# A change to a kernel

A Trainium2 kernel in raw Bass. Each change is traced through the code before it is run; then its result is given, and at the end why.

## The inputs

From the reference program:

~~~python
kernel_name = 'mk_adj_preln_d1_adj_r2_001c57'
_drawn_inputs = setup_inputs
def setup_inputs(seed: int=0):
    np.random.seed(seed)
    _w = jnp.asarray
    def _rec_inputs():
        import jax
        import jax.numpy as jnp
        _gk = jax.random.key(seed)
        x = 7.22e-05 + 1 * jax.random.normal(jax.random.fold_in(_gk, 1), (32, 256, 1024), jnp.float32)
        _a = jax.random.bernoulli(jax.random.fold_in(_gk, 2), 0.03125, (256, 256))
        _a = jnp.logical_or(_a, jnp.swapaxes(_a, -1, -2))
        _a = jnp.logical_or(_a, jnp.eye(256, dtype=bool))
        _af = _a.astype(jnp.float32)
        _af = _af * jax.random.uniform(jax.random.fold_in(_gk, 3), (256, 256), jnp.float32, 0.05, 0.0885215)
        adj = _af
        return (x, adj)
    x, adj = _rec_inputs()
    def _L0_gnn_setup():
        import jax, jax.numpy as jnp
        import numpy as np
        B, S, N = (8, 256, 1024)
        HID = 256
        K = 8
        def _construct_adj(x, k):
            Bn, Sn, Nn = x.shape
            fv = x.mean(axis=1)
            nf = fv / jnp.linalg.norm(fv, axis=1, keepdims=True)
            sim = nf[:, :, None] * nf[:, None, :]
            kk = min(k, Nn - 1)
            _, idx = jax.lax.top_k(sim, kk + 1)
            idx = idx[..., 1:]
            b_ix = jnp.arange(Bn)[:, None, None]
            r_ix = jnp.arange(Nn)[None, :, None]
            adj = jnp.zeros((Bn, Nn, Nn), x.dtype).at[b_ix, r_ix, idx].set(1.0)
            adj = jnp.maximum(adj, jnp.swapaxes(adj, 1, 2))
            d = jnp.arange(Nn)
            adj = adj.at[:, d, d].set(1.0)
            return adj
        def _gc(x, adj, W, b):
            deg = adj.sum(axis=2, keepdims=True)
            deg = jnp.where(deg == 0, jnp.ones_like(deg), deg)
            h = x @ W.T + b
            return jnp.einsum('bij,bjh->bih', adj / deg, h)
        key = jax.random.key(seed)
        k0, k1, k2 = jax.random.split(key, 3)
        x = jax.random.normal(k0, (B, S, N), jnp.float32)
        W1 = jax.random.normal(k1, (HID, S), jnp.float32) * 0.02
        b1 = jnp.zeros((HID,), jnp.float32)
        W2 = jax.random.normal(k2, (S, HID), jnp.float32) * 0.02
        b2 = jnp.zeros((S,), jnp.float32)
        return {'x': x, 'W1': W1, 'b1': b1, 'W2': W2, 'b2': b2}
    _L0_gnn_all = _L0_gnn_setup()
    _L0_gnn_in = {k: v for k, v in _L0_gnn_all.items() if k in ('b1', 'b2')}
    del _L0_gnn_all
    return {'x': x, 'adj': adj, 'L0_gnn_b1': _L0_gnn_in['b1'], 'L0_gnn_b2': _L0_gnn_in['b2']}
def setup_inputs(seed=0):
    import zlib
    import numpy as np
    out = dict(_drawn_inputs(seed))
    spreads = {'L0_gnn_b1': (0.0, 0.341), 'L0_gnn_b2': (0.0, 0.1)}
    factors = {}
    for name, (base, spread) in spreads.items():
        noise = np.random.default_rng([zlib.crc32(name.encode()), seed]).standard_normal(out[name].shape)
        drawn = base * np.exp(spread * noise) if base else spread * noise
        out[name] = jnp.asarray(drawn.astype(out[name].dtype))
    for name, factor in factors.items():
        out[name] = (out[name] * factor).astype(out[name].dtype)
    return out
~~~

## The kernel

This version passes the check below. Parts that the changes do not touch are left out, as marked.

~~~python
from contextlib import ExitStack
import numpy as np
import concourse.bass as bass
from concourse import mybir
F32 = mybir.dt.float32
F32R = mybir.dt.float32r
BF16 = mybir.dt.bfloat16
ALU = mybir.AluOpType
ACT = mybir.ActivationFunctionType
AX_X = mybir.AxisListType.X
P = 128
KF = 2
N = 1024
H = 512
G = 4
RING = 8
LEAD = 6
K_TOP = 8
NCLS = 8
T_MARK = -1e-30
M_MARK = -4.0
PAST = -5.0
BIG = -(2.0 ** 120)
C_COMMON, C_STATIC = 4, 6
D0 = float(K_TOP + 1)
def class_tables():
    bits = [(c & 1, 1 - (c >> 2), (c >> 1) & 1) for c in range(NCLS)]
    pick = np.array([[(1 - zc) * ms + zc * es for _, ms, es in bits] for zc, _, _ in bits], np.float32)
    adj = np.maximum(pick, pick.T)
    own = 1.0 - np.diag(adj)
    return adj, own
COLS = {}
def constants():
    adj, own = class_tables()
# ... lines 35 to 42 stand in the diff
        ("own", np.tile(own[None], (P, 1))),
        ("adj_common", np.tile(adj[None, :, C_COMMON] * D0, (P, 1))),
        ("adj_static", np.tile(adj[None, :, C_STATIC], (P, 1))),
# ... lines 46 to 52 stand in the diff
        COLS[name] = (at, at + a.shape[1])
        at += a.shape[1]
    small = np.concatenate([a for _, a in parts], 1).astype(np.float32)
    mask = np.zeros((P, G, P), np.float32)
    spread = np.zeros((P, G + 1, P), np.float32)
    for j in range(G):
        for c in range(NCLS):
            if c not in (C_COMMON, C_STATIC):
# ... lines 61 to 67 stand in the diff
    LOOPS = NB // RING - 1
    S_WID, T_WID = small.shape[1], staged.shape[1]
    with ExitStack() as ctx:
        def sb(name, shape, dt=F32):
            return ctx.enter_context(nc.sbuf_tensor(name, shape, dt))
        def pb(name, shape, dt=F32):
            return ctx.enter_context(nc.psum_tensor(name, shape, dt))
        def sem(name):
            return ctx.enter_context(nc.semaphore(name))
        xb = sb("xb", [P, RING, KF, N])
        hb = sb("hb", [P, RING, KF, N])
        h_hi = sb("h_hi", [P, KF, N], F32R)
        h_lo = sb("h_lo", [P, KF, N], F32R)
        r = sb("r", [P, KF, N])
# ... lines 82 to 97 stand in the diff
        stats = sb("stats", [P, KF, 2, 6])
        mv = sb("mv", [P, KF, 2])
        std = sb("std", [P, KF])
        rstd = sb("rstd", [P, 2, KF])
        nmean = sb("nmean", [P, 2, KF])
        h_tot = sb("h_tot", [P, RING, KF])
        h_top = sb("h_top", [P, 2, KF])
        h_sta = sb("h_sta", [P, 2, KF])
        best = sb("best", [G, 8])
        first = sb("first", [G, 8])
        cnt = sb("cnt", [P, 1])
        cnt_d = sb("cnt_d", [P, G * NCLS])
        cnt_b = sb("cnt_b", [P, G, NCLS])
        mix = sb("mix", [P, 2, G, NCLS, NCLS])
        deg = sb("deg", [P, G, NCLS])
        rdeg = sb("rdeg", [P, 2, G, NCLS])
        rdeg2 = sb("rdeg2", [P, 2, G])
        src1 = sb("src1", [P, KF, NCLS])
        pre = sb("pre", [P, KF, NCLS])
        src2 = sb("src2", [P, 2, KF, NCLS])
        beta = sb("beta", [P, 2, KF, 2])
# ... lines 119 to 132 stand in the diff
        x_loaded = [sem(f"x_loaded{i}") for i in range(RING)]
        x_stored = [sem(f"x_stored{i}") for i in range(RING)]
        consts_loaded = sem("consts_loaded")
        zeroed = sem("zeroed")
        consts_ready = sem("consts_ready")
        stats_ready = sem("stats_ready")
        std_ready = sem("std_ready")
# ... lines 140 to 154 stand in the diff
        sums_ready = sem("sums_ready")
        src1_ready = sem("src1_ready")
        x1_done = sem("x1_done")
        beta_ready = sem("beta_ready")
        hhi_ready = sem("hhi_ready")
        hlo_ready = sem("hlo_ready")
# ... lines 161 to 167 stand in the diff
        l2_done = sem("l2_done")
        out_ready = sem("out_ready")
        dve_stats = sem("dve_stats")
        dve_rstd = sem("dve_rstd")
        dve_top = sem("dve_top")
        dve_pre = sem("dve_pre")
# ... lines 174 to 179 stand in the diff
        dve_init = sem("dve_init")
        block = ctx.enter_context(nc.Block())
        def slots(eng, slot):
            if LOOPS > 1:
                with eng.Fori(0, LOOPS, 1) as it:
                    for j in range(RING):
# ... lines 186 to 192 left out
        def at(it, j, per, k):
            return it * (RING * per) + (per * j + k)
        def at_group(it, j, per, k):
            return it * (RING // G * per) + (per * (j // G) + k)
        @block.sync
        def _(sp):
            sp.dma_start(xb[:, 0], x[0].rearrange("(k p) n -> p k n", p=P)).then_inc(x_loaded[0], 16)
            sp.dma_start(cst[:], small).then_inc(consts_loaded, 16)
            sp.dma_start(r[:].rearrange("p k n -> p (k n)")[:, 0:T_WID], staged).then_inc(consts_loaded, 16)
# ... lines 202 to 204 left out
            for b in range(1, RING):
                sp.dma_start(xb[:, b], x[b].rearrange("(k p) n -> p k n", p=P)).then_inc(x_loaded[b], 16)
            x_all = x.rearrange("b (k p) n -> p b k n", p=P)
            out_all = out.rearrange("b (k p) n -> p b k n", p=P)
            def slot(it, j, last):
                b = it * RING + j
                sp.wait_ge(out_ready, at(it, j, 4, 8))
# ... lines 212 to 214 left out
                if not last:
                    sp.wait_ge(x_stored[j], it * 16 + 16)
                    nb = it * RING + (j + RING)
                    nxt = x_all[:, nb:nb + 1] if isinstance(nb, int) else x_all[:, bass.ds(nb, 1)]
                    sp.dma_start(xb[:, j:j + 1], nxt).then_inc(x_loaded[j], 16)
            slots(sp, slot)
            for j in range(RING):
# ... lines 222 to 238 stand in the diff
                nc.scalar.activation(h_hi[:, :, n], hb[:, a, :, n], ACT.Copy).then_inc(hhi_ready, 1)
            def relu(it, j, half, m):
                u = 2 * half + m
                par = j % 2
                act.wait_ge(l1_done, at(it, j, 4, u + 1))
                if u == 0:
                    act.wait_ge(beta_ready, at(it, j, 1, 1))
                com = dict(bias=beta[:, par, m, 0:1], scale=1.0 / (D0 * D0))
                if half == 0:
                    nc.scalar.activation(r[:, m, K_TOP + 1:H], ps[u][:, K_TOP + 1:H], ACT.Relu,
                                         accum_out=acc[:, m, 0:1], **com)
                    nc.scalar.activation(r[:, m, 0:1], ps[u][:, 0:1], ACT.Relu,
                                         accum_out=acc[:, m, 1:2], **com)
                    last = nc.scalar.activation(
                        r[:, m, 1:K_TOP + 1], ps[u][:, 1:K_TOP + 1], ACT.Relu, bias=beta[:, par, m, 1:2],
                        scale=rdeg2[:, (j // G) % 2, j % G:j % G + 1],
                        accum_out=src2[:, par, m, C_STATIC:C_STATIC + 1])
                else:
# ... lines 257 to 285 stand in the diff
        @block.gpsimd
        def _(pool):
            def sum_chunks(it, j, k):
# ... lines 289 to 296 stand in the diff
                pool.wait_ge(hhi_ready, at(it, j, 2, 2 * k + half + 1))
                nc.gpsimd.tensor_tensor(h_lo[:, :, n], hb[:, a, :, n], h_hi[:, :, n].bitcast(F32),
                                        ALU.subtract).then_inc(hlo_ready, 1)
            def sources(it, j, k):
                t = j + k
                a, par, gp, g = t % RING, t % 2, (t // G) % 2, t % G
                rd = rdeg[:, gp, g]
                pool.wait_ge(sums_ready, at(it, j, 1, k + 1))
                if t % G == 0:
                    pool.wait_ge(deg_ready, at_group(it, t, 1, 1))
                for c, sums in ((slice(0, 4), h_tot[:, a]), (slice(4, 8, 2), h_top[:, par]),
                                (slice(5, 8, 2), h_sta[:, par])):
                    n = len(range(*c.indices(NCLS)))
                    last = nc.gpsimd.tensor_tensor(
                        src1[:, :, c], rd[:, c].unsqueeze(1).broadcast_to([P, KF, n]),
                        sums.unsqueeze(2).broadcast_to([P, KF, n]), ALU.mult)
                last.then_inc(src1_ready, 1)
            def tables(it, j, k):
# ... lines 315 to 325 stand in the diff
                                      c_("adj_common").unsqueeze(1).broadcast_to([P, G, NCLS]))
                nc.gpsimd.tensor_tensor(
                    mx[:, :, :, C_STATIC], c_("adj_static").unsqueeze(1).broadcast_to([P, G, NCLS]),
                    deg[:, :, C_STATIC].unsqueeze(2).broadcast_to([P, G, NCLS]),
                    ALU.mult).then_inc(pool_group, 1)
                pool.wait_ge(pool_group, at_group(it, t, 2, 1))
                nc.gpsimd.tensor_tensor(
                    mx, mx, c_("keep_own").rearrange("p (c s) -> p c s", c=NCLS).unsqueeze(1).broadcast_to(shape),
                    ALU.add).then_inc(pool_group, 1)
                pool.wait_ge(pool_group, at_group(it, t, 2, 2))
                nc.gpsimd.tensor_tensor(
                    mx, mx, rdeg[:, gp].unsqueeze(3).broadcast_to(shape), ALU.mult).then_inc(mix_ready, 1)
            pool.wait_ge(consts_ready, 1)
            for a in range(LEAD):
                sum_chunks(0, 0, a)
# ... lines 341 to 373 stand in the diff
                pe.wait_ge(code_ready, at_group(it, t, 1, 1))
                for half in range(2):
# ... lines 376 to 381 stand in the diff
                t = j + k
                if t % G == 0:
                    pe.wait_ge(cnt_copied, at_group(it, t, 1, 1))
                for half in range(2):
                    n = slice(half * H, half * H + H)
                    last = nc.tensor.matmul(ps_c[:, n], spread[:, t % G], code[:, n], start=True, stop=True)
                last.then_inc(cls_done, 1)
            def class_values(it, j, k):
                pe.wait_ge(src1_ready, at(it, j, 1, k + 1))
                pe.wait_ge(sums_ready, at(it, j, 1, k + 1))
                for m in range(KF):
                    for kf in range(KF):
# ... lines 394 to 456 stand in the diff
            def hold(s, value):
                dve.wait_ge(s, value)
                nc.vector.memset(cell[:], 0.0)
            def moments(it, j, k):
                a = (j + k) % RING
                q = (j + k) // RING
                dve.wait_ge(x_loaded[a], it * 16 + 16 * (q + 1))
                for kf in range(KF):
                    for half in range(2):
                        last = nc.vector.bn_stats(stats[:, kf, half], xb[:, a, kf, half * H:half * H + H])
                last.then_inc(dve_stats, 1)
                hold(dve_stats, at(it, j, 1, k + 1))
                for kf in range(KF):
                    last = nc.vector.bn_aggr(mv[:, kf], stats[:, kf].rearrange("p a b -> p (a b)"))
                last.then_inc(stats_ready, 1)
            def scales(it, j, k):
                a = (j + k) % RING
                dve.wait_ge(std_ready, at(it, j, 1, k + 1))
                nc.vector.reciprocal(rstd[:, a % 2], std[:]).then_inc(dve_rstd, 1)
                dve.wait_ge(dve_rstd, at(it, j, 1, k + 1))
                nc.vector.scalar_tensor_tensor(nmean[:, a % 2], mv[:, :, 0], -1.0, rstd[:, a % 2],
                                               ALU.mult, ALU.mult).then_inc(norm_ready, 1)
            def node_sums(it, j, k):
                t = j + k
                a, par = t % RING, t % 2
                dve.wait_ge(h_ready, at(it, j, 1, k + 1))
                nc.vector.tensor_reduce(h_sta[:, par], hb[:, a, :, 1:K_TOP + 1], AX_X, ALU.add)
                dve.wait_ge(cls_done, at(it, j, 1, k + 1))
# ... lines 485 to 492 stand in the diff
                par, gp, g = t % 2, (t // G) % 2, t % G
                dve.wait_ge(x1_done, at(it, j, 1, k + 1))
                nc.vector.tensor_tensor(pre[:], X1, bias1[:].unsqueeze(2).broadcast_to([P, KF, NCLS]),
                                        ALU.add).then_inc(dve_pre, 1)
                dve.wait_ge(dve_pre, at(it, j, 1, k + 1))
                nc.vector.tensor_scalar(src2[:, par], pre[:], 0.0, None, ALU.max)
                nc.vector.tensor_tensor(
                    beta[:, par], pre[:, :, C_COMMON:NCLS:2],
                    rdeg[:, gp, g, C_COMMON:NCLS:2].unsqueeze(1).broadcast_to([P, KF, 2]),
                    ALU.mult).then_inc(beta_ready, 1)
            def split_r(it, j, half):
# ... lines 504 to 510 stand in the diff
                nc.vector.tensor_reduce(src2[:, par, :, C_COMMON], acc[:], AX_X, ALU.add).then_inc(dve_acc, 1)
                if g == 0:
                    dve.wait_ge(mix_ready, at_group(it, j, 1, 1))
                dve.wait_ge(dve_acc, at(it, j, 1, 1))
                for kf in range(KF):
                    last = nc.vector.tensor_tensor(
                        prod[:, kf], src2[:, par, kf].unsqueeze(1).broadcast_to([P, NCLS, NCLS]),
# ... lines 518 to 531 stand in the diff
                    half, m = divmod(u, 2)
                    n = slice(half * H, half * H + H)
# ... lines 534 to 563 stand in the diff
                nc.vector.tensor_scalar(onehot[:, gp], ps_c[:], c_("cls"), None, ALU.is_equal, ALU.add,
# ... lines 565 to 596 stand in the diff
            node_sums(0, 0, 0)
            class_biases(0, 0, 0)
# ... lines 599 to 620 stand in the diff
    from concourse.bass_utils import run_bass_kernel_spmd
    small, staged = constants()
    arrays = {
        "x": np.ascontiguousarray(x),
        "w_t": np.ascontiguousarray(np.asarray(adj).T),
        "b1": np.ascontiguousarray(np.asarray(L0_gnn_b1).reshape(KF, P).T),
# ... lines 627 to 631 left out
    ins = [nc.dram_tensor(name, a.shape, F32, kind="ExternalInput").ap() for name, a in arrays.items()]
# ... lines 633 to 636 left out
~~~

## The check

Each version is built for the chip and then run in the instruction-level simulator with its race detector on. The run must end, and the outputs must be finite and agree with the reference within bounds. A version can fail by a data race, a semaphore race, a deadlock, NaN or inf, wrong values, a read of memory that it has not written, or a refusal by the build. The simulator fills memory that was never written with NaN and refuses most reads of bytes that still belong to an earlier tile.

## Change 1, to the kernel above

~~~diff
--- before.py
+++ after.py
@@ -35,8 +35,9 @@
     keep_own = np.diag(np.where(np.isin(np.arange(NCLS), (C_COMMON, C_STATIC)), 0.0, own))
     row = np.arange(P) % 32
     parts = [
-        ("cls", np.where(row < 16, row % 8, -1.0)[:, None]),
-        ("lo", np.where((row >= 8) & (row < 16), -1.0, 0.0)[:, None]),
+        ("cls", np.where(row < 24, row % 8, -1.0)[:, None]),
+        ("less_hi", np.where((row >= 8) & (row < 24), -1.0, 0.0)[:, None]),
+        ("less_mid", np.where((row >= 16) & (row < 24), -1.0, 0.0)[:, None]),
         ("eps", np.full((P, 1), 1e-5)),
         ("adj", np.tile(adj.reshape(1, -1), (P, 1))),
         ("keep_own", np.tile(keep_own.reshape(1, -1), (P, 1))),
@@ -46,7 +47,6 @@
         ("pick_n", np.array([[float(p % 32 < NCLS and (p // 32) * NCLS + p % 32 == q) for q in range(G * NCLS)]
                              for p in range(P)])),
         ("ones", np.ones((P, P))),
-        ("col", np.tile((np.arange(2 * P - 1) == P - 1)[None], (P, 1))),
     ]
     at = 0
     for name, a in parts:
@@ -61,7 +61,8 @@
                 mask[32 * j + c, j] = BIG
         spread[j, j] = 1.0
         spread[j, G, 32 * j:32 * j + 32] = 1.0
-    staged = np.concatenate([mask.reshape(P, -1), spread.reshape(P, -1)], 1)
+    col = np.tile((np.arange(P + G - 1) == G - 1)[None], (P, 1)).astype(np.float32)
+    staged = np.concatenate([mask.reshape(P, -1), spread.reshape(P, -1), col], 1)
     return small, staged
 def build(nc, x, w_t, b1, b2, small, staged, out):
     NB = x.shape[0]
@@ -82,16 +83,18 @@
         r_hi = sb("r_hi", [P, KF, N], F32R)
         r_lo = sb("r_lo", [P, KF, N], F32R)
         hsum = sb("hsum", [P, N])
+        hsum_hi = sb("hsum_hi", [P, N], F32R)
+        hsum_lo = sb("hsum_lo", [P, N], F32R)
+        col = sb("col", [P, P + G - 1], F32R)
         fv = sb("fv", [G, N + 8])
         code = sb("code", [P, N], BF16)
-        onehot = sb("onehot", [P, 2, N], F32R)
-        junk = sb("junk", [P, N], BF16)
+        onehot = sb("onehot", [P, 2, N], BF16)
         cell = sb("cell", [1, 1])
         w = sb("w", [P, KF, KF * P])
         w_hi = sb("w_hi", [P, KF, KF * P], F32R)
         w_lo = sb("w_lo", [P, KF, KF * P], F32R)
         cst = sb("cst", [P, S_WID])
-        mask = sb("mask", [P, G, P], F32R)
+        mask = sb("mask", [P, G, P], BF16)
         spread = sb("spread", [P, G + 1, P], BF16)
         bias1 = sb("bias1", [P, KF])
         bias2 = sb("bias2", [P, KF])
@@ -119,14 +122,16 @@
         acc = sb("acc", [P, KF, 3])
         prod = sb("prod", [P, KF, NCLS, NCLS])
         src3 = sb("src3", [P, KF, 96 + P])
-        v_hi = sb("v_hi", [P, KF * P], F32R)
-        tab = sb("tab", [P, KF * P], F32R)
+        v_hi = sb("v_hi", [P, KF * P], BF16)
+        v_rest = sb("v_rest", [P, KF * P])
+        tab = sb("tab", [P, KF * P], BF16)
         ps = [pb(f"ps{u}", [P, H]) for u in range(4)]
         ps_fv = pb("ps_fv", [P, N])
         ps_c = pb("ps_c", [P, N])
         V2 = ps_c[:, 0:KF * P]
         X1 = ps_c[:, KF * P:KF * P + KF * NCLS].rearrange("p (m c) -> p m c", m=KF)
         NBC = ps_c[:, H - G * NCLS:H]
+        junk = r_hi[:, :, H:N]
         def c_(name):
             a, b = COLS[name]
             return cst[:, a:b]
@@ -140,15 +145,17 @@
         norm_ready = sem("norm_ready")
         h_ready = sem("h_ready")
         hsum_ready = sem("hsum_ready")
+        hshi_ready = sem("hshi_ready")
+        hslo_ready = sem("hslo_ready")
         fv_done = sem("fv_done")
         fv_copied = sem("fv_copied")
+        zero_ready = sem("zero_ready")
         code_ready = sem("code_ready")
         spread_done = sem("spread_done")
         onehot_ready = sem("onehot_ready")
         cntd_ready = sem("cntd_ready")
         cnt_done = sem("cnt_done")
         cnt_copied = sem("cnt_copied")
-        mixn_ready = sem("mixn_ready")
         deg_ready = sem("deg_ready")
         mix_ready = sem("mix_ready")
         cls_done = sem("cls_done")
@@ -161,7 +168,7 @@
         l1_done = sem("l1_done")
         r_ready = sem("r_ready")
         rhi_ready = sem("rhi_ready")
-        rlo_ready = sem("rlo_ready")
+        rlo_ready = [sem("rlo_ready0"), sem("rlo_ready1")]
         src3_ready = sem("src3_ready")
         v2_done = sem("v2_done")
         tab_ready = sem("tab_ready")
@@ -174,6 +181,8 @@
         dve_acc = sem("dve_acc")
         dve_prod = sem("dve_prod")
         dve_vhi = sem("dve_vhi")
+        dve_rest = sem("dve_rest")
+        dve_mid = sem("dve_mid")
         dve_deg = sem("dve_deg")
         dve_group = sem("dve_group")
         pool_group = sem("pool_group")
@@ -222,17 +231,27 @@
                 sp.wait_ge(x_stored[j], 16 * (NB // RING))
         @block.scalar
         def _(act):
-            def normalise(it, j, k):
-                a = (j + k) % RING
+            def root(it, j, k):
                 act.wait_ge(stats_ready, at(it, j, 1, k + 1))
                 nc.scalar.activation(std[:], mv[:, :, 1], ACT.Sqrt,
                                      bias=c_("eps")).then_inc(std_ready, 1)
-                act.wait_ge(norm_ready, at(it, j, 1, k + 1))
-                for kf in range(KF):
-                    last = nc.scalar.activation(
-                        hb[:, a, kf], xb[:, a, kf], ACT.Relu, bias=nmean[:, a % 2, kf:kf + 1],
-                        scale=rstd[:, a % 2, kf:kf + 1], accum_out=h_tot[:, a, kf:kf + 1])
-                last.then_inc(h_ready, 1)
+            def normalise(it, j, k, kf):
+                a = (j + k) % RING
+                if kf == 0:
+                    act.wait_ge(norm_ready, at(it, j, 1, k + 1))
+                last = nc.scalar.activation(
+                    hb[:, a, kf], xb[:, a, kf], ACT.Relu, bias=nmean[:, a % 2, kf:kf + 1],
+                    scale=rstd[:, a % 2, kf:kf + 1], accum_out=h_tot[:, a, kf:kf + 1])
+                if kf == KF - 1:
+                    last.then_inc(h_ready, 1)
+            def split_sum(it, j, k):
+                act.wait_ge(hsum_ready, at(it, j, 1, k + 1))
+                if not (isinstance(it, int) and it == 0 and j + k == 0):
+                    act.wait_ge(fv_done, at(it, j, 1, k))
+                nc.scalar.activation(hsum_hi[:], hsum[:], ACT.Copy).then_inc(hshi_ready, 1)
+            def take_sums(it, j, k):
+                act.wait_ge(fv_done, at(it, j, 1, k + G))
+                nc.scalar.activation(fv[:, 0:N], ps_fv[0:G], ACT.Copy).then_inc(fv_copied, 1)
             def split_h(it, j, k, half):
                 a = (j + k) % RING
                 n = slice(half * H, half * H + H)
@@ -257,29 +276,45 @@
                     last = nc.scalar.activation(r[:, m, H:N], ps[u][:], ACT.Relu,
                                                 accum_out=acc[:, m, 2:3], **com)
                 last.then_inc(r_ready, 1)
-            def split_r(it, j, half):
+            def split_r(it, j, half, more):
                 act.wait_ge(r_ready, at(it, j, 4, 2 * half + 2))
+                if half == 1 and more:
+                    act.wait_ge(sums_ready, at(it, j, 1, 2))
                 n = slice(half * H, half * H + H)
                 nc.scalar.activation(r_hi[:, :, n], r[:, :, n], ACT.Copy).then_inc(rhi_ready, 1)
             act.wait_ge(consts_ready, 1)
             for a in range(LEAD):
-                normalise(0, 0, a)
+                root(0, 0, a)
+                normalise(0, 0, a, 0)
+                normalise(0, 0, a, 1)
                 if a == 0:
                     act.wait_ge(h_ready, 1)
                     split_h(0, 0, 0, 0)
                     split_h(0, 0, 0, 1)
+                split_sum(0, 0, a)
+                if a == G - 1:
+                    take_sums(0, 0, 0)
             def slot(it, j, last):
+                more = not (last and j == RING - 1)
+                ahead = not (last and j >= RING - LEAD)
+                if j % G == 2 and not (last and j >= G):
+                    take_sums(it, j, 2)
+                if ahead:
+                    root(it, j, LEAD)
                 relu(it, j, 0, 0)
+                if ahead:
+                    normalise(it, j, LEAD, 0)
                 relu(it, j, 0, 1)
-                split_r(it, j, 0)
+                split_r(it, j, 0, more)
                 relu(it, j, 1, 0)
+                if ahead:
+                    normalise(it, j, LEAD, 1)
                 relu(it, j, 1, 1)
-                split_r(it, j, 1)
-                more = not (last and j == RING - 1)
+                split_r(it, j, 1, more)
                 if more:
                     split_h(it, j, 1, 0)
-                if not (last and j >= RING - LEAD):
-                    normalise(it, j, LEAD)
+                if ahead:
+                    split_sum(it, j, LEAD)
                 if more:
                     split_h(it, j, 1, 1)
             slots(act, slot)
@@ -289,8 +324,17 @@
                 a = (j + k) % RING
                 pool.wait_ge(h_ready, at(it, j, 1, k + 1))
                 if not (isinstance(it, int) and it == 0 and j + k == 0):
-                    pool.wait_ge(fv_done, at(it, j, 1, k))
+                    pool.wait_ge(hslo_ready, at(it, j, 1, k))
                 nc.gpsimd.tensor_tensor(hsum[:], hb[:, a, 0], hb[:, a, 1], ALU.add).then_inc(hsum_ready, 1)
+            def split_sum(it, j, k):
+                pool.wait_ge(hshi_ready, at(it, j, 1, k + 1))
+                nc.gpsimd.tensor_tensor(hsum_lo[:], hsum[:], hsum_hi[:].bitcast(F32),
+                                        ALU.subtract).then_inc(hslo_ready, 1)
+            def split_r(it, j, half):
+                n = slice(half * H, half * H + H)
+                pool.wait_ge(rhi_ready, at(it, j, 2, half + 1))
+                nc.gpsimd.tensor_tensor(r_lo[:, :, n], r[:, :, n], r_hi[:, :, n].bitcast(F32),
+                                        ALU.subtract).then_inc(rlo_ready[half], 1)
             def split_h(it, j, k, half):
                 a = (j + k) % RING
                 n = slice(half * H, half * H + H)
@@ -315,11 +359,7 @@
                 t = j + k
                 gp = (t // G) % 2
                 mx = mix[:, gp]
-                pool.wait_ge(cnt_copied, at_group(it, t, 1, 1))
                 shape = [P, G, NCLS, NCLS]
-                nc.gpsimd.tensor_tensor(
-                    mx, c_("adj").rearrange("p (c s) -> p c s", c=NCLS).unsqueeze(1).broadcast_to(shape),
-                    cnt_b[:].unsqueeze(2).broadcast_to(shape), ALU.mult).then_inc(mixn_ready, 1)
                 pool.wait_ge(deg_ready, at_group(it, t, 1, 1))
                 nc.gpsimd.tensor_tensor(rdeg2[:, gp], rdeg[:, gp, :, C_STATIC], rdeg[:, gp, :, C_STATIC], ALU.mult)
                 nc.gpsimd.tensor_copy(mx[:, :, :, C_COMMON],
@@ -341,33 +381,40 @@
                 if a == 0:
                     split_h(0, 0, 0, 0)
                     split_h(0, 0, 0, 1)
-                if a == G - 1:
-                    tables(0, 0, 0)
+                split_sum(0, 0, a)
+            tables(0, 0, 0)
             sources(0, 0, 0)
             def slot(it, j, last):
                 more = not (last and j == RING - 1)
+                ahead = not (last and j >= RING - LEAD)
+                split_r(it, j, 0)
+                if j % G == G - 1 and not (last and j >= G):
+                    tables(it, j, 1)
                 if more:
                     sources(it, j, 1)
+                if ahead:
+                    sum_chunks(it, j, LEAD)
+                if more:
                     split_h(it, j, 1, 0)
+                if ahead:
+                    split_sum(it, j, LEAD)
+                if more:
                     split_h(it, j, 1, 1)
-                if not (last and j >= RING - LEAD):
-                    sum_chunks(it, j, LEAD)
-                if j % G == 2 and not (last and j >= G):
-                    tables(it, j, 2)
             slots(pool, slot)
         @block.tensor
         def _(pe):
             def column_sums(it, j, k):
                 t = j + k
-                pe.wait_ge(hsum_ready, at(it, j, 1, k + 1))
+                pe.wait_ge(hslo_ready, at(it, j, 1, k + 1))
                 if t % G == 0 and not (isinstance(it, int) and it == 0 and t == 0):
-                    pe.wait_ge(fv_copied, at_group(it, t, 1, 0))
-                a, _ = COLS["col"]
-                col = cst[:, a + P - 1 - t % G:a + 2 * P - 1 - t % G]
+                    pe.wait_ge(zero_ready, at_group(it, t, 1, 0))
+                row = col[:, G - 1 - t % G:G - 1 - t % G + P]
                 for half in range(2):
                     n = slice(half * H, half * H + H)
-                    last = nc.tensor.matmul(ps_fv[:, n], col, hsum[:, n], start=(t % G == 0),
-                                            stop=(t % G == G - 1), skip_group_check=True)
+                    for part in (hsum_hi, hsum_lo):
+                        last = nc.tensor.matmul(
+                            ps_fv[:, n], row, part[:, n], start=(t % G == 0 and part is hsum_hi),
+                            stop=(t % G == G - 1 and part is hsum_lo), skip_group_check=True)
                 last.then_inc(fv_done, 1)
             def spread_group(it, j, k):
                 t = j + k
@@ -376,6 +423,8 @@
                     n = slice(half * H, half * H + H)
                     last = nc.tensor.matmul(ps_c[:, n], spread[:, G], code[:, n], start=True, stop=True)
                 last.then_inc(spread_done, 1)
+            def spread_counts(it, j, k):
+                t = j + k
                 pe.wait_ge(cntd_ready, at_group(it, t, 1, 1))
                 nc.tensor.matmul(NBC, c_("ones"), cnt_d[:], start=True, stop=True).then_inc(cnt_done, 1)
             def spread_batch(it, j, k):
@@ -394,63 +443,75 @@
                         last = nc.tensor.matmul(X1[:, m], w[:, kf, m * P:m * P + P], src1[:, kf],
                                                 start=(kf == 0), stop=(kf == KF - 1))
                 last.then_inc(x1_done, 1)
-            def product(u, hi, lo, last_of_group):
-                half, m = divmod(u, 2)
-                n, mm = slice(half * H, half * H + H), slice(m * P, m * P + P)
+            def product(half, hi, lo, lo_ready, between=None):
+                n = slice(half * H, half * H + H)
+                for part in range(2):
+                    if part:
+                        if between is not None:
+                            between()
+                        pe.wait_ge(*lo_ready)
+                    for m in range(KF):
+                        mm = slice(m * P, m * P + P)
+                        for kf in range(KF):
+                            for wt, mov in (((w_hi, lo),) if part else ((w_hi, hi), (w_lo, hi))):
+                                nc.tensor.matmul(ps[2 * half + m][:], wt[:, kf, mm], mov[:, kf, n],
+                                                 start=(part == 0 and kf == 0 and wt is w_hi), stop=False,
+                                                 skip_group_check=True)
+            def layer1(it, j, half):
+                n = slice(half * H, half * H + H)
+                pe.wait_ge(hhi_ready, at(it, j, 2, half + 1))
+                pe.wait_ge(out_ready, at(it, j, 4, 2 * half + 2))
+                product(half, h_hi, h_lo, (hlo_ready, at(it, j, 2, half + 1)))
+                for m in range(KF):
+                    nc.tensor.matmul(ps[2 * half + m][:], mask[:, j % G], onehot[:, (j // G) % 2, n],
+                                     start=False, stop=True, skip_group_check=True).then_inc(l1_done, 1)
+            def layer2(it, j, half):
+                pe.wait_ge(rhi_ready, at(it, j, 2, half + 1))
+                product(half, r_hi, r_lo, (rlo_ready[half], at(it, j, 1, 1)),
+                        (lambda: class_terms(it, j)) if half == 1 else None)
+            def class_terms(it, j):
+                pe.wait_ge(src3_ready, at(it, j, 1, 1))
+                a = 96 - 32 * (j % G)
                 for kf in range(KF):
-                    for i, (wt, mov) in enumerate(((w_hi, hi), (w_hi, lo), (w_lo, hi))):
-                        nc.tensor.matmul(ps[u][:], wt[:, kf, mm], mov[:, kf, n],
-                                         start=(kf == 0 and i == 0), stop=False)
-            def layer1(it, j):
-                for u in range(4):
-                    half, m = divmod(u, 2)
-                    n = slice(half * H, half * H + H)
-                    if m == 0:
-                        pe.wait_ge(hlo_ready, at(it, j, 2, half + 1))
-                    pe.wait_ge(out_ready, at(it, j, 4, u + 1))
-                    product(u, h_hi, h_lo, False)
-                    nc.tensor.matmul(ps[u][:], mask[:, j % G], onehot[:, (j // G) % 2, n],
-                                     start=False, stop=True).then_inc(l1_done, 1)
-            def layer2(it, j):
-                for u in range(4):
-                    half, m = divmod(u, 2)
-                    if m == 0:
-                        pe.wait_ge(rlo_ready, at(it, j, 2, half + 1))
-                    product(u, r_hi, r_lo, False)
-                    if u == 2:
-                        pe.wait_ge(src3_ready, at(it, j, 1, 1))
-                        a = 96 - 32 * (j % G)
-                        for kf in range(KF):
-                            last = nc.tensor.matmul(V2, src3[:, kf, a:a + P], w[:, kf],
-                                                    start=(kf == 0), stop=(kf == KF - 1))
-                        last.then_inc(v2_done, 1)
+                    last = nc.tensor.matmul(V2, src3[:, kf, a:a + P], w[:, kf],
+                                            start=(kf == 0), stop=(kf == KF - 1))
+                last.then_inc(v2_done, 1)
+            def add_terms(it, j):
                 pe.wait_ge(tab_ready, at(it, j, 1, 1))
                 for u in range(4):
                     half, m = divmod(u, 2)
                     n = slice(half * H, half * H + H)
                     nc.tensor.matmul(ps[u][:], tab[:, m * P:m * P + P], onehot[:, (j // G) % 2, n],
-                                     start=False, stop=True).then_inc(l2_done, 1)
+                                     start=False, stop=True, skip_group_check=True).then_inc(l2_done, 1)
             pe.wait_ge(consts_ready, 1)
             for a in range(G):
                 column_sums(0, 0, a)
             spread_group(0, 0, 0)
+            column_sums(0, 0, G)
+            spread_counts(0, 0, 0)
             spread_batch(0, 0, 0)
-            for a in range(G, LEAD):
-                column_sums(0, 0, a)
             class_values(0, 0, 0)
             def slot(it, j, last):
                 more = not (last and j == RING - 1)
+                grouped = j % G == G - 1 and not (last and j >= G)
+                if not (last and j >= RING - LEAD + 1):
+                    column_sums(it, j, LEAD - 1)
+                layer1(it, j, 0)
                 if more:
                     pe.wait_ge(beta_ready, at(it, j, 1, 1))
+                    if grouped:
+                        spread_group(it, j, 1)
+                    else:
+                        spread_batch(it, j, 1)
+                layer1(it, j, 1)
+                if grouped:
+                    spread_counts(it, j, 1)
                     spread_batch(it, j, 1)
-                layer1(it, j)
+                layer2(it, j, 0)
                 if more:
                     class_values(it, j, 1)
-                layer2(it, j)
-                if not (last and j >= RING - LEAD):
-                    column_sums(it, j, LEAD)
-                if j % G == 2 and not (last and j >= G):
-                    spread_group(it, j, 2)
+                layer2(it, j, 1)
+                add_terms(it, j)
             slots(pe, slot)
         @block.vector
         def _(dve):
@@ -485,8 +546,10 @@
                 for kf in range(KF):
                     if kf > 0:
                         dve.wait_ge(dve_top, at(it, j, 1, k + 1))
-                    last = nc.vector.scalar_tensor_tensor(junk[:], ps_c[:], 4.0, hb[:, a, kf], ALU.is_lt,
-                                                          ALU.mult, accum_out=h_top[:, par, kf:kf + 1])
+                    last = nc.vector.scalar_tensor_tensor(
+                        junk, ps_c[:].rearrange("p (h n) -> p h n", h=2), 4.0,
+                        hb[:, a, kf].rearrange("p (h n) -> p h n", h=2), ALU.is_lt, ALU.mult,
+                        accum_out=h_top[:, par, kf:kf + 1])
                     last.then_inc(dve_top if kf == 0 else sums_ready, 1)
             def class_biases(it, j, k):
                 t = j + k
@@ -504,7 +567,7 @@
                 n = slice(half * H, half * H + H)
                 dve.wait_ge(rhi_ready, at(it, j, 2, half + 1))
                 nc.vector.tensor_tensor(r_lo[:, :, n], r[:, :, n], r_hi[:, :, n].bitcast(F32),
-                                        ALU.subtract).then_inc(rlo_ready, 1)
+                                        ALU.subtract).then_inc(rlo_ready[half], 1)
             def class_terms(it, j):
                 par, gp, g = j % 2, (j // G) % 2, j % G
                 dve.wait_ge(r_ready, at(it, j, 4, 4))
@@ -518,14 +581,19 @@
                         mix[:, gp, g], ALU.mult)
                 last.then_inc(dve_prod, 1)
                 dve.wait_ge(dve_prod, at(it, j, 1, 1))
-                for dup in range(2):
+                for dup in range(3):
                     last = nc.vector.tensor_reduce(src3[:, :, 96 + 8 * dup:104 + 8 * dup], prod[:], AX_X, ALU.add)
                 last.then_inc(src3_ready, 1)
             def table(it, j):
                 dve.wait_ge(v2_done, at(it, j, 1, 1))
                 nc.vector.tensor_copy(v_hi[:], V2).then_inc(dve_vhi, 1)
                 dve.wait_ge(dve_vhi, at(it, j, 1, 1))
-                nc.vector.scalar_tensor_tensor(tab[:], v_hi[:].bitcast(F32), c_("lo"), V2,
+                nc.vector.scalar_tensor_tensor(v_rest[:], v_hi[:], c_("less_hi"), V2,
+                                               ALU.mult, ALU.add).then_inc(dve_rest, 1)
+                dve.wait_ge(dve_rest, at(it, j, 1, 1))
+                nc.vector.tensor_copy(v_hi[:], v_rest[:]).then_inc(dve_mid, 1)
+                dve.wait_ge(dve_mid, at(it, j, 1, 1))
+                nc.vector.scalar_tensor_tensor(tab[:], v_hi[:], c_("less_mid"), v_rest[:],
                                                ALU.mult, ALU.add).then_inc(tab_ready, 1)
             def finish(it, j):
                 for u in range(4):
@@ -534,30 +602,32 @@
                     dve.wait_ge(l2_done, at(it, j, 4, u + 1))
                     nc.vector.scalar_tensor_tensor(xb[:, j, m, n], ps[u][:], bias2[:, m:m + 1],
                                                    xb[:, j, m, n], ALU.add, ALU.add).then_inc(out_ready, 1)
-            def top_nodes(it, j, k):
-                t = j + k
-                n_step = [0]
-                def link(ins):
-                    n_step[0] += 1
+            def top_nodes(it, j, k, part):
+                t = j + k
+                def link(ins, n):
                     ins.then_inc(dve_group, 1)
-                    hold(dve_group, at_group(it, t, TOP_STEPS, n_step[0]))
-                dve.wait_ge(fv_done, at(it, j, 1, k + G))
-                nc.vector.memset(first[:], PAST)
-                nc.vector.memset(fv[:, N:], PAST)
-                if not (isinstance(it, int) and it == 0 and t == 0):
-                    dve.wait_ge(cls_done, at(it, j, 1, k))
-                nc.vector.tensor_scalar(code[0:G], ps_fv[0:G], 0.0, 4.0, ALU.is_equal, ALU.add)
-                link(nc.vector.tensor_copy(fv[:, 0:N], ps_fv[0:G]))
-                nc.vector.tensor_scalar(code[0:G, 1:K_TOP + 1], code[0:G, 1:K_TOP + 1], 2.0, None,
-                                        ALU.add).then_inc(fv_copied, 1)
-                link(nc.vector.max(best[:], fv[:, 0:N]))
-                link(nc.vector.tensor_copy(first[:, 0:1], best[:, 0:1]))
-                link(nc.vector.match_replace(fv[:], first[:], fv[:], T_MARK))
-                link(nc.vector.max(best[:], fv[:, 0:N]))
-                link(nc.vector.match_replace(fv[:, 0:N], best[:], fv[:, 0:N], M_MARK))
-                nc.vector.scalar_tensor_tensor(code[0:G], fv[:, 0:N], 0.0, code[0:G], ALU.min,
-                                               ALU.add).then_inc(code_ready, 1)
-            def group_tables(it, j, k):
+                    hold(dve_group, at_group(it, t, 5, n))
+                if part == 0:
+                    if not (isinstance(it, int) and it == 0 and t == 0):
+                        dve.wait_ge(cls_done, at(it, j, 1, k))
+                    nc.vector.memset(first[:], PAST)
+                    nc.vector.memset(fv[:, N:], PAST)
+                    hold(fv_copied, at_group(it, t, 1, 1))
+                    link(nc.vector.max(best[:], fv[:, 0:N]), 1)
+                    link(nc.vector.tensor_copy(first[:, 0:1], best[:, 0:1]), 2)
+                    link(nc.vector.match_replace(fv[:], first[:], fv[:], T_MARK), 3)
+                else:
+                    link(nc.vector.max(best[:], fv[:, 0:N]), 4)
+                    nc.vector.tensor_scalar(code[0:G], ps_fv[0:G], 0.0, 4.0, ALU.is_equal,
+                                            ALU.add).then_inc(zero_ready, 1)
+                    nc.vector.match_replace(fv[:, 0:N], best[:], fv[:, 0:N], M_MARK)
+                    dve.wait_ge(zero_ready, at_group(it, t, 1, 1))
+                    nc.vector.tensor_scalar(code[0:G, 1:K_TOP + 1], code[0:G, 1:K_TOP + 1], 2.0, None,
+                                            ALU.add).then_inc(dve_group, 1)
+                    dve.wait_ge(dve_group, at_group(it, t, 5, 5))
+                    nc.vector.scalar_tensor_tensor(code[0:G], fv[:, 0:N], 0.0, code[0:G], ALU.min,
+                                                   ALU.add).then_inc(code_ready, 1)
+            def group_onehot(it, j, k):
                 t = j + k
                 gp = (t // G) % 2
                 dve.wait_ge(spread_done, at_group(it, t, 1, 1))
@@ -565,32 +635,42 @@
                                         accum_out=cnt[:]).then_inc(onehot_ready, 1)
                 dve.wait_ge(onehot_ready, at_group(it, t, 1, 1))
                 nc.vector.tensor_scalar(cnt_d[:], c_("pick_n"), cnt[:], None, ALU.mult).then_inc(cntd_ready, 1)
+            def group_degrees(it, j, k):
+                t = j + k
+                gp = (t // G) % 2
+                shape = [P, G, NCLS, NCLS]
                 dve.wait_ge(cnt_done, at_group(it, t, 1, 1))
                 nc.vector.tensor_copy(cnt_b[:].rearrange("p g c -> p (g c)"), NBC).then_inc(cnt_copied, 1)
-                dve.wait_ge(mixn_ready, at_group(it, t, 1, 1))
+                dve.wait_ge(cnt_copied, at_group(it, t, 1, 1))
+                nc.vector.tensor_tensor(
+                    mix[:, gp], c_("adj").rearrange("p (c s) -> p c s", c=NCLS).unsqueeze(1).broadcast_to(shape),
+                    cnt_b[:].unsqueeze(2).broadcast_to(shape), ALU.mult).then_inc(dve_deg, 1)
+                dve.wait_ge(dve_deg, at_group(it, t, 3, 1))
                 nc.vector.tensor_reduce(deg[:], mix[:, gp], AX_X, ALU.add).then_inc(dve_deg, 1)
-                dve.wait_ge(dve_deg, at_group(it, t, 2, 1))
+                dve.wait_ge(dve_deg, at_group(it, t, 3, 2))
                 nc.vector.tensor_tensor(deg[:], deg[:], c_("own").unsqueeze(1).broadcast_to([P, G, NCLS]),
                                         ALU.add).then_inc(dve_deg, 1)
-                dve.wait_ge(dve_deg, at_group(it, t, 2, 2))
+                dve.wait_ge(dve_deg, at_group(it, t, 3, 3))
                 nc.vector.reciprocal(rdeg[:, gp], deg[:]).then_inc(deg_ready, 1)
-            TOP_STEPS = 6
             nc.vector.memset(code[:], 0.0).then_inc(zeroed, 1)
             nc.vector.memset(src3[:], 0.0).then_inc(zeroed, 1)
             dve.wait_ge(consts_loaded, 16 * 5)
             flat = r[:].rearrange("p k n -> p (k n)")
             nc.vector.tensor_copy(mask[:].rearrange("p g n -> p (g n)"), flat[:, 0:G * P])
-            nc.vector.tensor_copy(spread[:].rearrange("p g n -> p (g n)"), flat[:, G * P:T_WID])
+            nc.vector.tensor_copy(spread[:].rearrange("p g n -> p (g n)"), flat[:, G * P:(2 * G + 1) * P])
+            nc.vector.tensor_copy(col[:], flat[:, (2 * G + 1) * P:T_WID])
             nc.vector.tensor_copy(w_hi[:], w[:]).then_inc(dve_init, 1)
             dve.wait_ge(dve_init, 1)
             nc.vector.tensor_tensor(w_lo[:], w[:], w_hi[:].bitcast(F32), ALU.subtract).then_inc(out_ready, 4)
             dve.wait_ge(out_ready, 4)
-            nc.vector.memset(junk[:], 0.0).then_inc(consts_ready, 1)
+            nc.vector.memset(cell[:], 0.0).then_inc(consts_ready, 1)
             for a in range(G):
                 moments(0, 0, a)
                 scales(0, 0, a)
-            top_nodes(0, 0, 0)
-            group_tables(0, 0, 0)
+            top_nodes(0, 0, 0, 0)
+            top_nodes(0, 0, 0, 1)
+            group_onehot(0, 0, 0)
+            group_degrees(0, 0, 0)
             for a in range(G, LEAD):
                 moments(0, 0, a)
                 scales(0, 0, a)
@@ -599,22 +679,24 @@
             def slot(it, j, last):
                 more = not (last and j == RING - 1)
                 ahead = not (last and j >= RING - LEAD)
-                if more:
-                    node_sums(it, j, 1)
                 if ahead:
                     moments(it, j, LEAD)
-                split_r(it, j, 0)
-                if ahead:
                     scales(it, j, LEAD)
+                if j % G == G - 1 and not (last and j >= G):
+                    group_onehot(it, j, 1)
+                    group_degrees(it, j, 1)
+                if more:
+                    node_sums(it, j, 1)
+                if j % G == 2 and not (last and j >= G):
+                    top_nodes(it, j, 2, 0)
+                class_terms(it, j)
+                split_r(it, j, 1)
                 if more:
                     class_biases(it, j, 1)
-                split_r(it, j, 1)
-                class_terms(it, j)
                 table(it, j)
                 finish(it, j)
                 if j % G == 2 and not (last and j >= G):
-                    top_nodes(it, j, 2)
-                    group_tables(it, j, 2)
+                    top_nodes(it, j, 2, 1)
             slots(dve, slot)
 def kernel(x, adj, L0_gnn_b1, L0_gnn_b2):
     import concourse.bacc as bacc
~~~

### Trace

1. Hunks in order.
   - Constants: `cls` covers rows below 24, `lo` becomes `less_hi`/`less_mid`, and `col` moves into `staged`.
   - Buffers: `hsum_hi`, `hsum_lo`, `col` and `v_rest` are new. `onehot`, `mask`, `v_hi` and `tab` turn BF16. `junk` aliases `r_hi[:, :, H:N]`.
   - Semaphores: `hshi_ready`, `hslo_ready`, `zero_ready`, `dve_rest` and `dve_mid` are new, `rlo_ready` becomes a pair, and `mixn_ready` is gone.
   - Scalar: `root`, `normalise` per kf, `split_sum`, `take_sums`, and a `sums_ready` wait in `split_r`.
   - Pool: `split_sum`, `split_r` half 0, and a moved `tables`.
   - Tensor: `column_sums` takes two parts, `spread_counts` is separate, and prologue and slot are reordered.
   - Vector: three-way table, `top_nodes` in two parts, `group_onehot`/`group_degrees`, and a reordered slot.

2. Staged data. `T_WID` = 4·128 + 5·128 + 131 = 1283, and `r` flattened has 2048 columns. `col` reads `flat[:, 1152:1283]`, which is 131 columns. The slice `G-1-t%G` to `+P` puts the one at column t%G: for t%G=0 it is 3:131 with the one at local 0, for t%G=3 it is 0:128 with the one at local 3. The layout is correct.

3. Three-way table. Copies land at src3 columns 96 to 119 of 224.
   - Rows 0-7: `v_rest`=V2 and `tab`=bf16(V2).
   - Rows 8-15: `v_rest`=V2-hi, and `less_mid`=0 gives mid.
   - Rows 16-23: rest minus mid.
   - The rewrite of `v_hi` follows `dve.wait_ge(dve_rest, ...)`, and the `tab` read follows `dve_mid`.
   - BIG is a power of two, so BF16 holds it. The values add up.

4. Can `junk` overwrite live `r_hi` half 1? Vector's `node_sums(it, j, 1)` comes after `finish` of slot j-1, which waited for all four `l2_done`, so the tensor reads are over. Scalar's half-1 write in slot j waits `sums_ready` at j+2, the increment of that same `node_sums`. In the final slot there is no new `junk` write. These waits cover the alias.

5. `r_lo` half 0 now comes from Pool, and its operands are SBUF. The tensor engine waits `rlo_ready[0]` at j+1. Pool's write in slot j follows `rhi_ready`, which follows `r_ready` and `l1_done` of slot j, hence the earlier layer-2 matmuls, since the Trainium skill's TensorE page states that matmuls complete in program order. Ordered.

6. The prologue, engine by engine, with it=0 so that `at(0, 0, 1, v)` = v.
   - Vector: `for a in range(G): moments; scales` gives `norm_ready` as far as the fourth batch. Then come `top_nodes` 0 and 1, `group_onehot(0, 0, 0)` and `group_degrees(0, 0, 0)`. Only afterwards does `for a in range(G, LEAD): moments, scales` run.
   - Tensor: `column_sums` for 0..3, `spread_group(0, 0, 0)`, `column_sums(0, 0, G)`, then `spread_counts(0, 0, 0)`.
   - Scalar: batches 0..5, with `take_sums(0, 0, 0)` at a=3.
   - Pool: batches 0..5, each with `sum_chunks` and `split_sum`, then `tables`.

7. First stage. Four `hslo_ready` increments let the tensor engine reach `fv_done`=4. Scalar's `take_sums` waits for 4 and gives `fv_copied`=1. Vector's part 0 passes `hold(fv_copied, 1)`, and part 1 gives `zero_ready`=1 and `code_ready`=1. `spread_group` passes and gives `spread_done`. `group_onehot` gives `cntd_ready`=1. Everything moves to this point.

8. Does `column_sums(0, 0, G)` find its input? Its first line is `pe.wait_ge(hslo_ready, at(it, j, 1, k + 1))` with k=4, so the value is 5. The fifth increment is Pool's `split_sum(0, 0, 4)`, which waits `hshi_ready` 5. That comes from Scalar's `split_sum(0, 0, 4)`, which waits `hsum_ready` 5. Pool's `sum_chunks(0, 0, 4)` gives that after `h_ready` 5, which comes from `normalise(0, 0, 4, 1)` after `norm_ready` 5. `norm_ready` 5 comes from Vector's `scales(0, 0, 4)`.

9. Can Vector reach `scales(0, 0, 4)`? It must first finish `group_degrees(0, 0, 0)`, whose first wait is `dve.wait_ge(cnt_done, at_group(it, t, 1, 1))`, value 1. The only printed increment of `cnt_done` is the NBC matmul in `spread_counts`, which follows `column_sums(0, 0, G)` in the tensor stream. So the tensor engine waits for the fifth `hslo_ready`, while Vector waits for `cnt_done` before producing the statistics of batch 4.

10. Could an early increment break this cycle? `hslo_ready` is incremented only in Pool's `split_sum`, once per batch, and has no initial credit. `norm_ready` is incremented only in `scales`; the loop before `group_degrees` is `range(G)`, four trips. Scalar at batch 4 also needs `stats_ready` 5 in `root`, from `moments(0, 0, 4)`, equally late. In the old tensor prologue `spread_group`, containing the NBC matmul, preceded every `column_sums` with a ≥ G, so Vector could go on. The cycle is new, and no timing avoids it.

11. Remaining places: the `hsum` rewrite waits the previous `hslo_ready`, and the `hsum_hi` rewrite waits `fv_done` of the previous batch. In the steady slot, `column_sums` with k=5 needs `hslo_ready` j+6, given in Pool's slot j-1, and `take_sums` at j=2 needs `fv_done` 8, met by t=7. One more hazard: `class_biases` reads X1 in bank 0 of `ps_c` after Vector's `src3_ready`, while the V2 matmul into the same bank waits only for `src3_ready` and earlier events. Formerly `class_biases` ran before `class_terms` on Vector. The columns are disjoint, but the Trainium skill's PSUM page says that overlapping access to one bank and quadrant collides. This lies in the slots, beyond the prologue.

12. Weighing: the unordered bank access in slot 0 and later would be a possible second fault. The prologue cycle of steps 8 and 9 is met first and holds on every schedule. The forecast is a hang before slot 0: the tensor engine at `hslo_ready` 5, Vector at `cnt_done` 1, Scalar at `stats_ready` 5, Pool at `h_ready` 5.

Verdict before the run: it deadlocks (chance of passing: 2 in 100).

### Result

The version deadlocked.

~~~text
DeadlockException: Deadlock detected!
simulate(): machine quiescent with 22 timeline(s) still parked — deadlock:
  core 0 I-1199: parked on SemWait { wait: SyncWait { sync_type: semaphore, id: 125, ant_name: Some("hslo_ready"), wait_mode: sem_ge_imm, wait_value: Some(5), wait_reg: None }, receive_overhead_ns: 12 }
  core 0 I-2746: parked on SemWait { wait: SyncWait { sync_type: semaphore, id: 133, ant_name: Some("cnt_done"), wait_mode: sem_ge_imm, wait_value: Some(1), wait_reg: None }, receive_overhead_ns: 7 }
  core 0 I-286: parked on SemWait { wait: SyncWait { sync_type: semaphore, id: 119, ant_name: Some("stats_ready"), wait_mode: sem_ge_imm, wait_value: Some(5), wait_reg: None }, receive_overhead_ns: 8 }
[cut]
~~~

## Trying a fix

Steps 8 and 9 found this fault. `hslo_ready` 5 is the tensor wait of `column_sums(0, 0, G)`, `cnt_done` 1 is Vector's in `group_degrees`, and `stats_ready` 5 is Scalar's in `root`. The remaining parked timelines are cut. A repair must issue `spread_counts` before batch 4's column sums.

~~~diff
--- before.py
+++ after.py
@@ -488,6 +488,6 @@
                 column_sums(0, 0, a)
             spread_group(0, 0, 0)
+            spread_counts(0, 0, 0)
             column_sums(0, 0, G)
-            spread_counts(0, 0, 0)
             spread_batch(0, 0, 0)
             class_values(0, 0, 0)
~~~

`spread_counts` needs only `cntd_ready` 1, which Vector gives before it waits for `cnt_done`. Vector can then produce batches 4 and 5, and `fv_done` still reaches 5 before slot 0. No count or allocation changes. The main risk is a fault hidden so far: the V2 matmul and the `class_biases` read of X1 share a bank of `ps_c` without ordering, though their columns are disjoint. The slot waits otherwise appear satisfiable, so passing is more likely than not. Chance of passing: 76 in 100.

The patched version failed with a data race.

~~~text
PsumBankConflict: PSUM bank conflict (core 0): DVE READ(ps_c) and the earlier PE WRITE(ps_c) both use PSUM bank 6, partitions 0-31, and nothing orders them: the earlier instruction is PE instruction #89 and engine DVE is only synchronized with PE instructions through #79. Two engines may not access one 2048-byte PSUM bank within the same 32-partition quadrant at the same time, reads included and whether or not their bytes overlap (here partitions 0-127 on PE and 0-127 on DVE): the bank is one single-ported RAM per partition and the hardware does not arbitrate. On trn2 the NEFF runs to completion and NRT reports TRAINIUM_NC_ERROR_TYPE_PSUM_COLLISION (NRT_EXEC_COMPLETED_WITH_ERR, code 1004), a colliding read can return corrupted data and a colliding Activation or DVE write is mostly dropped; measured for every pairing of a PE write, an Activation read or write and a DVE read or write in one block, clean across quadrants and across banks. Order the two with a semaphore wait, or put them on different banks. (neuron-cc's scheduler fences such pairs, in a pass concourse does not run; Tile 
~~~

### A second try, on top of the first

The first fault is gone: the run passes the prologue, and the collision raised in step 11 shows; the message's end is cut. Counting matmuls, the prologue issues 29. Slot 0 then adds 4, 14, 2, 14 and 12, so `class_values(0, 0, 1)` ends at #79 and gives `x1_done` 2. Eight products follow, and the V2 pair is #88 and #89. In `class_biases`, Vector reads X1 after `x1_done`. V2 lies in the same bank and waits only for `src3_ready`, which `class_terms` gives before that read. The change reversed these two Vector calls. A repair must finish the read before V2 starts. Placing `class_biases` before `class_terms` lets `src3_ready` cover the read, in every slot and without another semaphore.

~~~diff
--- before.py
+++ after.py
@@ -690,8 +690,8 @@
                 if j % G == 2 and not (last and j >= G):
                     top_nodes(it, j, 2, 0)
+                if more:
+                    class_biases(it, j, 1)
                 class_terms(it, j)
                 split_r(it, j, 1)
-                if more:
-                    class_biases(it, j, 1)
                 table(it, j)
                 finish(it, j)
~~~

The V2 matmuls wait for `src3_ready`, now given after the X1 read, so the bank has one user. The new order cannot block: `x1_done` j+2 needs `rlo_ready[0]` from Pool and `sums_ready` from the earlier `node_sums`, never the same slot's `src3_ready`. `src2` and `beta` alternate by parity, so batch j+1's values leave batch j's alone. The other `ps_c` writers have waits for their readers. A later race or a value error may still be hidden. Chance of passing: 82 in 100.

The patched version passed the check.

The run confirms both edits together; the swap alone removed the deadlock, and the patched version was not run on a chip. It cures both faults, and gives up the new order of `class_terms` before `class_biases` and batch 4's column sums ahead of `spread_counts`. The first try's "A repair must issue `spread_counts` before batch 4's column sums" is too strong: the cycle could also be broken on Vector's side. The second try's "A repair must finish the read before V2 starts" is too strong as well: as the printed message says, the two may also be put on different banks, and a wait that orders the read after the V2 matmuls would keep them apart too.

## Why change 1 failed

The deciding rule comes from the code: each queue executes its waits in program order, and no engine may wait, ahead of an increment in its own queue, for something that another engine produces only after that increment. Before the change, the prologue's `spread_group`, which held the NBC matmul, preceded every column sum from batch 4 on. The same waits would hang a chip (not run); the Trainium skill's page on debugging hangs names unsatisfiable semaphore waits as a cause.

The second fault has its own rule, from the Trainium skill's PSUM page: two engines must not use one bank in the same quadrant at once, even at disjoint columns. Vector's order protected the bank before: the X1 read came ahead of the signal that lets the V2 matmuls start.

The trace in hindsight. The forecast of the deadlock was right. Steps 8 to 10 decided it and hold. Recounted: `T_WID` 512 + 640 + 131 = 1283, `sums_ready` j + 2, `fv_done` 2 + 6 = 8. The first message confirms three of the four forecast waits; Pool's is not in the printed part. Step 11's second fault was real: it was hidden behind the deadlock and stopped the next run in slot 0, with V2 at columns 0 to 255 and X1 at 256 to 271 of one bank. The patched version keeps that layout and orders the two uses.

To carry over. When a prologue is reordered so that one engine takes an extra batch before releasing a semaphore, follow that batch's inputs back through every engine and check that none of them waits for the release. When a reader is moved past the signal that lets a matmul start, check whether both use the same PSUM bank.
